# A change to a kernel

A Trainium2 kernel in raw Bass. Each change is traced through the code before it is run; then its result is given, and at the end why.

## The inputs

From the reference program:

~~~python
kernel_name = 'mk_xattn_ffn_d1_seqx_r2_27e98e'
~~~

The reference program's inputs, by name, type and shape:

~~~text
x: float32 [1, 4096, 512]
ctx_1024: float32 [1, 3202, 512]
L0_xattn_Wq: float32 [512, 512]
L0_xattn_bq: float32 [512]
L0_xattn_Wk: float32 [512, 512]
L0_xattn_bk: float32 [512]
L0_xattn_Wv: float32 [512, 512]
L0_xattn_bv: float32 [512]
L0_xattn_Wo: float32 [512, 512]
L0_xattn_bo: float32 [512]
L0_ffn_W_experts: float32 [8, 512, 512]
L0_ffn_b_experts: float32 [8, 512]
L0_ffn_W_router: float32 [8, 512]
L0_ffn_b_router: float32 [8]
~~~

## The kernel

This version passes the check below. Parts that the changes do not touch are left out, as marked.

~~~python
from contextlib import ExitStack
import concourse.bass as bass
from concourse import mybir
F32 = mybir.dt.float32
F32R = mybir.dt.float32r
U32 = mybir.dt.uint32
ROW = 516
RSTD_AT, SHIFT_AT, MIX_AT = 512, 513, 514
I32 = mybir.dt.int32
ALU = mybir.AluOpType
ACT = mybir.ActivationFunctionType
AX = mybir.AxisListType
ds = bass.ds
P = 128
CH = 512
EPS = 1e-5
HEADS, DH = 16, 32
HG = P // DH
# ... lines 19 to 32 left out
def build_program(nc, x, ctxT, Wq, bq, Wk, bk, Wv, bv, Wo, bo, WeT, be, WrT, br, out):
    L, D = x.shape
    S = ctxT.shape[1]
    KT = D // P
    NG = HEADS // HG
    NC = L // CH
    NSC = -(-S // CH)
    NT = -(-S // P)
    SP_ = NT * P
    LAST = S - (NT - 1) * P
    NE = br.shape[0]
    SCALE = float(DH) ** -0.5
    TPC = CH // P
    def dram(name, shape, dt):
        return nc.dram_tensor(name, shape, dt, kind="Internal").ap()
    kh_d = dram("kh_scratch", [P, NG, SP_], F32)
    kl_d = dram("kl_scratch", [P, NG, SP_], F32)
    v_d = dram("v_scratch", [P, NT, D], F32)
    qh_d = dram("qh_scratch", [P, NG, L], F32)
    ql_d = dram("ql_scratch", [P, NG, L], F32)
    shift_d = dram("shift_scratch", [HG, NG, L], F32)
    o_d = dram("o_scratch", [HEADS, P, KT, 2 * P], F32)
    table = dram("token_rows", [L, 2 * ROW], F32)
    ctx = ExitStack()
    with ctx:
        def sb(name, shape, dt, where=None):
            return (where or ctx).enter_context(nc.sbuf_tensor(name, shape, dt))
        def sem(name):
            return ctx.enter_context(nc.semaphore(name))
        psum = ctx.enter_context(nc.psum_tensor("psum", [P, 8, CH], F32))
        ident = sb("ident", [P, P], F32)
        ident_ready = sem("ident_ready")
        unbounded = sb("unbounded", [1, 1], I32)
# ... lines 66 to 71 stand in the diff
        wr = sb("wr", [P, KT, NE], F32)
        bo_pair = sb("bo_pair", [P, D + P], F32R)
        br_all = sb("br_all", [P, NE], F32)
        small_in = sem("small_in")
        wo_in = sem("wo_in")
        wo_hi_ready = sem("wo_hi_ready")
        wo_lo_ready = sem("wo_lo_ready")
        bo_high_ready = sem("bo_high_ready")
        o_stored = sem("o_stored")
        shared_rows = sb("shared_rows", [P, 4, CH], F32)
        last = last_results(sb, sem, dram, shared_rows, o_d, o_stored)
        q_st.append(until_slots.enter_context(nc.sbuf_tensor("q_st1", [P, HG, CH], F32R, side="right")))
        o_in = [sem(f"o_in{b}") for b in range(2)]
        attended_high = sem("attended_high")
        attended_low = sem("attended_low")
        wo_mm = sem("wo_mm")
        table_filled = sem("table_filled")
        attention(nc, ExitStack(), sb, sem, psum, unbounded, locals())
        routed_experts(nc, sb, sem, psum, ident, locals())
def projections(nc, mem, sb0, sem, psum, ident, ident_ready, unbounded, g):
    L, D, S, KT, NG, NC, NSC, NT, LAST, TPC = (g[n] for n in "L D S KT NG NC NSC NT LAST TPC".split())
    x, ctxT, kh_d, kl_d, v_d, qh_d, ql_d, shift_d, SCALE = (g[n] for n in "x ctxT kh_d kl_d v_d qh_d ql_d shift_d SCALE".split())
    last_w = S - (NSC - 1) * CH
    with mem:
# ... lines 96 to 106 left out
        o_hi = [sb(f"o_hi{b}", [P, NG, CH], F32R) for b in range(2)]
        o_lo = [sb(f"o_lo{b}", [P, NG, CH], F32R) for b in range(2)]
        v_sb = [sb(f"v_sb{b}", [P, TPC, D], F32) for b in range(2)]
        xn = [sb(f"xn{b}", [P, TPC, D], F32) for b in range(2)]
        stats = sb("stats", [P, TPC, 6], F32)
        mv = sb("mv", [P, TPC, 2], F32)
        var = sb("var", [P, TPC], F32)
        std = sb("std", [P, TPC], F32)
        rstd = sb("rstd", [P, TPC], F32)
        tmp = sb("tmp", [P, TPC], F32)
        squares = sb("squares", [P, NG, CH], F32R)
        of_head = sb("of_head", [P, NG, P], F32R)
        k_norms = sb("k_norms", [P, NSC], F32)
        q_norms = sb("q_norms", [P, NC], F32)
        k_norm = sb("k_norm", [P, 1], F32)
        q_norm = sb("q_norm", [P, 1], F32)
        norms = sb("norms", [P, 1], F32)
        widest = sb("widest", [1, 1], F32)
        bound = sb("bound", [1, 1], F32)
# ... lines 126 to 132 stand in the diff
        w_lo_ready = sem("w_lo_ready")
        wq_lo_ready = sem("wq_lo_ready")
        c_in = [sem(f"c_in{b}") for b in range(2)]
        first_in = [sem(f"first_in{k}") for k in range(KT)]
        first_hi = sem("first_hi")
        first_lo = sem("first_lo")
        x_in = [sem(f"x_in{b}") for b in range(2)]
        c_hi = sem("c_hi")
        c_lo = sem("c_lo")
        k_mm = sem("k_mm")
        v_mm = sem("v_mm")
        k_hi = sem("k_hi")
        k_lo = sem("k_lo")
        v_out = sem("v_out")
        k_stored = [sem(f"k_stored{b}") for b in range(2)]
        v_stored = [sem(f"v_stored{b}") for b in range(2)]
        ln_step = sem("ln_step")
        stats_ready = sem("stats_ready")
        stats_passed = sem("stats_passed")
        var_ready = sem("var_ready")
        std_ready = sem("std_ready")
        xn_ready = sem("xn_ready")
        x_turned = sem("x_turned")
        x_hi = sem("x_hi")
        x_lo = sem("x_lo")
        q_mm = sem("q_mm")
# ... lines 159 to 165 stand in the diff
        k_summed = sem("k_summed")
        q_summed = sem("q_summed")
        k_searched = sem("k_searched")
        q_searched = sem("q_searched")
        fold = sem("fold")
        norms_turned = sem("norms_turned")
        widest_ready = sem("widest_ready")
# ... lines 173 to 179 stand in the diff
        places = TPC // per_place
        pairs = (NSC - 1) // 2
        assert NSC % 2 == 1 and NC % 2 == 0 and HG * NG * NC == P
        K_SUM_BANK, Q_SUM_BANK = 0, 3
        LN_STEPS = TPC + 5
        half = NG // 2
        def q_chunks(eng, body):
            body(0, 0, 0)
            with eng.Fori(0, (NC - 4) // 2) as i:
                body(i * 2 + 1, 1, i)
                body(i * 2 + 2, 0, i + 1)
            for c in range(NC - 3, NC):
                body(c, c % 2, c // 2)
        def ahead(c, n):
            return not isinstance(c, int) or c + n < NC
        with nc.Block() as block:
            @block.sync
            def _(sp):
                def load_ctx(c, b, w):
# ... lines 199 to 209 left out
                sp.dma_start(bv_all[:], g["bv"].rearrange("(o n) -> o n", o=1).to_broadcast([P, D])).then_inc(bias_in, 16)
# ... lines 211 to 234 left out
                c = 2 * (pairs - 1)
                sp.wait_ge(c_hi, c + 1)
                sp.wait_ge(c_lo, c + 1)
                load_ctx(c + 2, 0, last_w)
                store_kv(c, 0, CH)
                store_kv(c + 1, 1, CH)
                store_kv(c + 2, 0, last_w)
                def store_q(c, b):
                    sp.wait_ge(q_hi, (c + 1) * NG)
                    sp.wait_ge(q_lo, (c + 1) * NG)
                    sp.dma_start(qh_d[:, :, ds(c * CH, CH)], o_hi[b][:].bitcast(F32)).then_inc(q_stored[b], 16)
                    sp.dma_start(ql_d[:, :, ds(c * CH, CH)], o_lo[b][:].bitcast(F32)).then_inc(q_stored[b], 16)
                def next_x(c, b):
                    sp.wait_ge(x_turned, (c - 1) * KT)
                    load_x(c, b)
                next_x(2, 0)
                with sp.Fori(0, (NC - 4) // 2) as i:
                    for b in range(2):
# ... lines 253 to 266 stand in the diff
                    sp.wait_ge(q_stored[b], 32 * (NC // 2))
            @block.gpsimd
            def _(pool):
                pool.memset(ident[:], 0.0).then_inc(ident_ready, 1)
                pool.wait_ge(ident_ready, 1)
                pool.affine_select(out=ident[:], in_=ident[:], compare_op=ALU.not_equal, fill=1.0,
                                   base=0, pattern=[[-1, P]], channel_multiplier=1).then_inc(ident_ready, 1)
                def square(c, b, w, hi, squared, summed):
                    for j in range(NG):
                        pool.wait_ge(hi, c * NG + (j + 1))
                        if j == 0 and summed is not None:
                            pool.wait_ge(*summed)
                        h = o_hi[b][:, j, 0:w].bitcast(F32)
                        pool.tensor_tensor(squares[:, j, 0:w], h, h, ALU.mult).then_inc(squared, 1)
                square(0, 0, CH, k_hi, k_squared, None)
                pool.wait_ge(w_in[2], 16)
                pool.wait_ge(w_hi_ready, 3)
                pool.tensor_tensor(w_lo[2][:], w_raw[2][:], w_hi[2][:].bitcast(F32), ALU.subtract).then_inc(wq_lo_ready, 1)
                with pool.Fori(0, pairs - 1) as i:
# ... lines 286 to 290 left out
                with pool.Fori(0, NC // 2 - 1) as i:
                    square(i * 2 + 1, 1, CH, q_hi, q_squared, (q_summed, i * 2 + 1))
                    square(i * 2 + 2, 0, CH, q_hi, q_squared, (q_summed, i * 2 + 2))
                square(NC - 1, 1, CH, q_hi, q_squared, (q_summed, NC - 1))
            @block.scalar
            def _(act):
                for k in range(KT):
                    last = k == KT - 1
                    act.wait_ge(first_in[k], 32)
                    act.activation(w_hi[0][:, k, :], w_raw[0][:, k, :], ACT.Copy).then_inc(w_hi_ready if last else first_hi, 1)
                    act.activation(a_hi[0][:, k, :], raw[0][:, k, :], ACT.Copy).then_inc(c_hi if last else first_hi, 1)
                def ctx_chunk(c, b, i, w):
                    act.wait_ge(c_in[b], 16 * (i + b))
                    act.wait_ge(v_mm, (c - 1) * TPC)
                    act.activation(a_hi[b][:, :, 0:w], raw[b][:, :, 0:w], ACT.Copy).then_inc(c_hi, 1)
# ... lines 306 to 312 left out
                act.activation(w_hi[1][:], w_raw[1][:], ACT.Copy).then_inc(w_hi_ready, 1)
                act.wait_ge(w_in[2], 16)
                act.activation(w_hi[2][:], w_raw[2][:], ACT.Copy).then_inc(w_hi_ready, 1)
# ... lines 316 to 329 left out
                def x_split(c, b):
                    for k in range(KT):
                        act.wait_ge(x_turned, c * KT + (k + 1))
                        act.activation(a_hi[b][:, k, :], psum[:, k, :], ACT.Copy).then_inc(x_hi, 1)
                def q_split(c, b, i, js):
                    if js.start == 0:
                        act.wait_ge(q_stored[b], i * 32)
                    for j in js:
                        act.wait_ge(q_mm, c * NG + (j + 1))
                        act.activation(o_hi[b][:, j, :], psum[:, 4 + j, :], ACT.Identity,
                                       bias=bq_col[:, j:j + 1]).then_inc(q_hi, 1)
                act.wait_ge(v_mm, (NSC - 1) * TPC + last_w // P + 1)
                for b in range(2):
                    act.wait_ge(k_stored[b], 32 * ((NSC + 1 - b) // 2))
                x_split(0, 0)
                x_stats(1)
                def q_chunk(c, b, i):
                    q_split(c, b, i, range(half))
                    if ahead(c, 1):
                        x_split(c + 1, 1 - b)
                    q_split(c, b, i, range(half, NG - 1))
                    if ahead(c, 2):
                        x_stats(c + 2)
                    q_split(c, b, i, range(NG - 1, NG))
                q_chunks(act, q_chunk)
# ... lines 355 to 361 stand in the diff
                    dve.wait_ge(w_hi_ready, n + 1)
                    dve.tensor_tensor(w_lo[n][:], w_raw[n][:], w_hi[n][:].bitcast(F32), ALU.subtract).then_inc(w_lo_ready, 1)
                def ctx_low(c, b, w):
                    dve.wait_ge(c_hi, c + 1)
                    dve.tensor_tensor(a_lo[b][:, :, 0:w], raw[b][:, :, 0:w], a_hi[b][:, :, 0:w].bitcast(F32),
                                      ALU.subtract).then_inc(c_lo, 1)
                def k_low(c, b, w):
                    for j in range(NG):
                        dve.wait_ge(k_hi, c * NG + (j + 1))
                        dve.scalar_tensor_tensor(out=o_lo[b][:, j, 0:w], in0=psum[:, j, 0:w], scalar=bk_col[:, j:j + 1],
                                                 in1=o_hi[b][:, j, 0:w].bitcast(F32), op0=ALU.add, op1=ALU.subtract).then_inc(k_lo, 1)
                def v_chunk(c, b, i, w):
                    dve.wait_ge(v_stored[b], i * 16)
                    for t in range(-(-w // P)):
                        n = min(P, w - t * P)
                        dve.wait_ge(v_mm, c * TPC + (t + 1))
                        dve.tensor_tensor(v_sb[b][0:n, t, :], psum[0:n, 4 + t, :], bv_all[0:n, :], ALU.add).then_inc(v_out, 1)
                        if t == min(1, w // P - 1):
                            search(k_norms, c, K_SUM_BANK, w, k_summed, k_searched)
# ... lines 381 to 392 left out
                for j in range(NG):
                    for h in range(HG):
                        dve.memset(of_head[h * DH:(h + 1) * DH, j, HG * j + h:HG * j + h + 1].bitcast(F32), 1.0).then_inc(selector, 1)
# ... lines 396 to 445 left out
                def q_search(c):
                    search(q_norms, c, Q_SUM_BANK, CH, q_summed, q_searched)
# ... lines 448 to 458 left out
                    if ahead(c, 2):
                        ln(c + 2, b, i + 1)
                    q_low(c, b, range(half, NG))
                q_chunks(dve, q_chunk)
                q_search(NC - 1)
                dve.wait_ge(k_searched, NSC)
                dve.wait_ge(q_searched, NC)
                dve.tensor_reduce(k_norm[:], k_norms[:], AX.X, ALU.max).then_inc(fold, 1)
                dve.tensor_reduce(q_norm[:], q_norms[:], AX.X, ALU.max).then_inc(fold, 1)
                dve.wait_ge(fold, 2)
                dve.tensor_tensor(norms[:], k_norm[:], q_norm[:], ALU.mult).then_inc(fold, 1)
                dve.wait_ge(norms_turned, 1)
                dve.tensor_reduce(widest[:], psum[0:1, K_SUM_BANK, 0:P], AX.X, ALU.max).then_inc(widest_ready, 1)
                dve.wait_ge(bound_ready, 1)
                dve.tensor_scalar(neg_bound[:], ones_row[:, 0:1].to_broadcast([1, CH]), bound[:], -1.0, ALU.mult, ALU.mult).then_inc(neg_ready, 1)
                dve.tensor_scalar(too_wide[:], bound[:], WIDEST / SCALE, None, ALU.is_le).then_inc(fold, 1)
                dve.wait_ge(fold, 4)
                dve.tensor_scalar(too_wide[:], too_wide[:], -1.0, 1.0, ALU.mult, ALU.add).then_inc(fold, 1)
# ... lines 477 to 482 stand in the diff
                    terms = [(k, a, b) for k in range(KT) for a, b in ((0, 0), (0, 1), (1, 0))]
                    for q, (k, a, b) in enumerate(terms):
                        mm = pe.matmul(psum[0:m, bank, 0:n], lhs[a](k), rhs[b](k), start=q == 0, stop=q == len(terms) - 1)
                    return mm
                def sum_squares(c, bank, w, squared, summed):
                    pe.wait_ge(squared, (c + 1) * NG)
                    for j in range(NG):
                        mm = pe.matmul(psum[:, bank, 0:w], of_head[:, j, :], squares[:, j, 0:w], start=j == 0, stop=j == NG - 1)
                    mm.then_inc(summed, 1)
                def k_products(c, b, w):
                    pe.wait_ge(k_searched, c)
                    pe.wait_ge(c_hi, c + 1)
                    pe.wait_ge(c_lo, c + 1)
                    pe.wait_ge(k_lo, c * NG)
                    for j in range(NG):
                        products(j, P, w, [lambda k, W=W: W[0][:, k, j * P:(j + 1) * P] for W in (w_hi, w_lo)],
                                 [lambda k, A=A: A[b][:, k, 0:w] for A in (a_hi, a_lo)]).then_inc(k_mm, 1)
                def v_products(c, b, w):
# ... lines 501 to 534 left out
                def turn(c, b):
                    pe.wait_ge(xn_ready, c + 1)
                    pe.wait_ge(x_lo, c * KT)
                    for k in range(KT):
                        if k == Q_SUM_BANK and not (isinstance(c, int) and c < 2):
# ... lines 540 to 558 left out
                def q_chunk(c, b, i):
                    q_products(c, b, range(half))
                    if not (isinstance(c, int) and c == 0):
                        sum_squares(c - 1, Q_SUM_BANK, CH, q_squared, q_summed)
# ... lines 563 to 566 left out
                pe.wait_ge(q_searched, NC - 1)
                sum_squares(NC - 1, Q_SUM_BANK, CH, q_squared, q_summed)
# ... lines 569 to 571 left out
                pe.matmul(psum[:, Q_SUM_BANK, :], ones_row[:], neg_bound[:], start=True, stop=True).then_inc(neg_spread, 1)
def last_results(sb, sem, dram, shared_rows, o_d, o_stored):
    recip, o_sb = shared_rows[:, 0, :], [shared_rows[:, 1 + b, :] for b in range(2)]
    spread = sb("spread", [P, CH // DH], F32)
    spread_inv = sb("spread_inv", [P, CH // DH], F32)
# ... lines 577 to 586 left out
def load_queries(sp, g, b, it, count):
    for r, src in enumerate((g["qh_d"], g["ql_d"], g["qh_d"])):
        sp.dma_start(g["q_st"][b][r * DH:(r + 1) * DH, :, :].bitcast(F32),
                     src.rearrange("(h d) j l -> d h (j l)", d=DH)[:, :, ds(it * CH, CH)]).then_inc(count, 16)
def load_shift(sp, g, b, it, count):
    sp.dma_start(g["q_st"][b][3 * DH:3 * DH + 1, :, :].bitcast(F32),
                 g["shift_d"].rearrange("(o h) j l -> o h (j l)", o=1)[:, :, ds(it * CH, CH)]).then_inc(count, 16)
def attended(q_st, head):
    return q_st[head % 2][:, 0:2].rearrange("p h n -> p (h n)").rearrange("p (k u r) -> p k u r", u=2, r=P)
def attended_parts(q_st, i):
    part = q_st[i % 2][:, 2:4].rearrange("p h n -> p (h n)").rearrange("p (a k r) -> p a k r", a=2, r=P)
    return part[:, 0], part[:, 1]
def load_attended(eng, g, head):
    eng.dma_start(attended(g["q_st"], head).bitcast(F32), g["o_d"][head].rearrange("p k (u r) -> p k u r", u=2)).then_inc(g["o_in"][head % 2], 16)
def split_attended_high(act, g, i):
# ... lines 602 to 604 left out
    act.activation(attended_parts(g["q_st"], i)[0], attended(g["q_st"], i // 2)[:, :, i % 2, :].bitcast(F32), ACT.Copy).then_inc(g["attended_high"], 1)
def split_attended_low(dve, g, i):
    hi, lo = attended_parts(g["q_st"], i)
    dve.wait_ge(g["attended_high"], i + 1)
    dve.tensor_tensor(lo, attended(g["q_st"], i // 2)[:, :, i % 2, :].bitcast(F32), hi.bitcast(F32), ALU.subtract).then_inc(g["attended_low"], 1)
def project_rows(pe, psum, g, i, bank):
    hi, lo = attended_parts(g["q_st"], i)
    NG, wo_hi, wo_lo = g["NG"], g["wo_hi"], g["wo_lo"]
# ... lines 613 to 619 left out
def store_result(eng, a, j, c):
    place = a["o_d"].rearrange("n (a d) k r -> n d a k r", d=DH)
    b, k = c % 2, c // 2
    for h in range(HG):
        eng.dma_start(place[ds(j * HG + h, 1), :, 2 * b:2 * b + 2, ds(k, 1), :].rearrange("o d a x r -> (o d) a (x r)"),
                      a["o_sb"][c % 2][h * DH:(h + 1) * DH, :].rearrange("p (a r) -> p a r", a=2)).then_inc(a["o_stored"], 16)
def spread_sums(pool, a, it):
    pool.wait_ge(a["sums_copied"], it + 1)
    pool.dma_start(a["sum_d"], a["recip"][0:P:DH, :]).then_inc(a["bounced"], 16)
    pool.wait_ge(a["bounced"], it * 32 + 16)
    pool.dma_start(a["spread"][:], a["sum_d"].rearrange("h (p f) -> (h p) f", p=DH)).then_inc(a["sums_spread"], 16)
def broadcast_inverses(pool, a, it):
    pool.wait_ge(a["inverted"], it + 1)
    pool.dma_start(a["inv_d"].rearrange("h (p f) -> (h p) f", p=DH), a["spread_inv"][:]).then_inc(a["bounced"], 16)
    pool.wait_ge(a["bounced"], it * 32 + 32)
    for h in range(HG):
        pool.dma_start(a["recip"][h * DH:(h + 1) * DH, :], a["inv_d"][h:h + 1, :].to_broadcast([DH, CH])).then_inc(a["inv_in"], 16)
# ... lines 637 to 644 left out
def attention(nc, mem, sb0, sem, psum, unbounded, g):
    S, SP_, NG, NC, NT, LAST, SCALE, D = (g[n] for n in "S SP_ NG NC NT LAST SCALE D".split())
    kh_d, kl_d, v_d, qh_d, ql_d, shift_d = (g[n] for n in "kh_d kl_d v_d qh_d ql_d shift_d".split())
    NIT = NG * NC
    NT = NT - 1
    REST = HG * LAST
    REST_ROWS = 2 * DH + REST
    NP = 2 * NT + 1
    ROWS = 3 * DH
    FILLS = 4
    ident = g["ident"]
    SH = ROWS
    O_BANK, SUM_BANK = 6, 7
    results = g["last"]
    TPC = CH // P
    STORES = HG * 16
    with mem:
# ... lines 662 to 664 left out
        q_st = [q[0:SH + 1] for q in g["q_st"]]
        v_st = sb("v_st", [P, NT, P], F32)
        ones = sb("ones", [P, DH], F32)
# ... lines 668 to 679 left out
        recip, o_sb = (results[n] for n in "recip o_sb".split())
        mx = sb("mx", [P, TPC, HG, 2], F32)
        mxx = sb("mxx", [P, HG, TPC], F32)
        neg = sb("neg", [P, HG, TPC], F32R)
        cuts = [0, *PIECE_ENDS, NT]
        pieces = [(a, b - a) for a, b in zip(cuts, cuts[1:])]
        K_PIECES = len(pieces)
        piece_of = {a: n for n, (a, _) in enumerate(pieces)}
        filled = sem("filled")
        rows_filled = sem("rows_filled")
        rest_v_stage = sem("rest_v_stage")
        rest_high = sem("rest_high")
        rest_ready = sem("rest_ready")
        rest_used = sem("rest_used")
        ma_k_in = sem("ma_k_in")
        ma_q_in = sem("ma_q_in")
        ma_mm = sem("ma_mm")
        ma_max = sem("ma_max")
# ... lines 698 to 704 stand in the diff
        s_ready = sem("s_ready")
        exp_done = sem("exp_done")
        pv_done = sem("pv_done")
        added = sem("added")
        sums_ready, sums_copied, o_final, o_left = (results[n] for n in "sums_ready sums_copied o_final o_left".split())
        small_in, wo_in, wo_hi_ready, wo_lo_ready, o_stored = (
            g[n] for n in "small_in wo_in wo_hi_ready wo_lo_ready o_stored".split())
        wo_hi, wo_lo, wr, bo_pair, br_all = (g[n] for n in "wo_hi wo_lo wr bo_pair br_all".split())
        bo_high_ready = g["bo_high_ready"]
        def load_k(sp, j, first, n, count):
            for r, src in enumerate((kh_d, kh_d, kl_d)):
                sp.dma_start(k_st[r * DH:(r + 1) * DH, :, first:first + n].bitcast(F32),
                             src[:, ds(j, 1), first:first + n].rearrange("(h d) o s -> d (h o) s", d=DH)).then_inc(count, 16)
        assert NP % S_RING == 0 and LAST == 2
        def place(t, half):
            n = 2 * t + half
            return n + (n >= REST_PAIR)
        def pair(n):
# ... lines 723 to 736 left out
        with nc.Block() as block:
            @block.gpsimd
            def _(pool):
                fill_rows(pool, (0, HG // 2), rows_filled)
                pool.wait_ge(rows_filled, K_PIECES)
                pool.memset(bo_pair[:, D:].bitcast(F32), 0.0).then_inc(rows_filled, 1)
                pool.wait_ge(rows_filled, K_PIECES + 1)
                for r in (0, DH):
                    pool.memset(bo_pair[r:r + 1, D:].bitcast(F32), 1.0).then_inc(rows_filled, 1)
                pool.wait_ge(rows_filled, K_PIECES + 3)
                pool.wait_ge(wo_hi_ready, 1)
                pool.tensor_tensor(wo_lo, wo_raw[:], wo_hi.bitcast(F32), ALU.subtract).then_inc(wo_lo_ready, 1)
                pool.wait_ge(wo_lo_ready, 1)
                def divide(it):
                    spread_sums(pool, results, it)
                    broadcast_inverses(pool, results, it)
                for it in range(NIT - 1):
                    divide(it)
                    if it == 1:
                        pool.wait_ge(bo_high_ready, 1)
                        pool.tensor_tensor(bo_pair[DH:2 * DH, 0:D], bo_raw[DH:2 * DH, :], bo_pair[DH:2 * DH, 0:D].bitcast(F32), ALU.subtract).then_inc(wo_lo_ready, 1)
# ... lines 758 to 763 stand in the diff
                        with sp.Fori(0, NC) as c:
                            sp.wait_ge(ma_mm, j * (NC * TPC * HG * 2) + c * (TPC * HG * 2))
                            load_queries(sp, g, 0, j * NC + c, ma_q_in)
                            sp.wait_ge(ma_neg, j * NC + c + 1)
                            for h in range(HG):
                                sp.dma_start(shift_d[h, ds(j, 1), ds(c * CH, CH)].rearrange("o (t p) -> p (o t)", p=P),
                                             neg[:, h, :].bitcast(F32), allow_slow_non_contiguous=True).then_inc(ma_stored, 16)
                    sp.wait_ge(ma_stored, NIT * HG * 16)
                    load_queries(sp, g, 0, 0, ma_q_in)
                    load_shift(sp, g, 0, 0, ma_q_in)
                def queries(it, b):
                    load_queries(sp, g, b, it, q_in[b])
                    load_shift(sp, g, b, it, q_in[b])
                def keys(j, before, n):
                    a, m = pieces[n]
                    if before is not None:
                        sp.wait_ge(s_ready, before * NP + place(a + m - 1, 1) + 1)
                    sp.wait_ge(k_in[n % 2], 48 * (arrivals(j, n) - 1))
# ... lines 782 to 788 left out
                def result(it):
                    j, c = divmod(it, NC)
                    sp.wait_ge(o_final, it + 1)
                    store_result(sp, results, j, c)
                def step(it):
                    j, c = divmod(it, NC)
                    reload = c == NC - 1 and j + 1 < NG
                    if reload:
                        for n in range(K_PIECES - 1):
                            keys(j + 1, it, n)
                            values(j + 1, it, n)
                    if it > 0:
                        result(it - 1)
                    if reload:
                        keys(j + 1, it, K_PIECES - 1)
                    if it + 2 < NIT:
                        sp.wait_ge(s_ready, (it + 1) * NP)
                        queries(it + 2, it % 2)
                    if reload:
                        values(j + 1, it, K_PIECES - 1)
                keys(0, None, 0)
                for n in range(K_PIECES):
# ... lines 811 to 816 stand in the diff
                    for h in range(HG):
                        sp.dma_start(rest_raw[o + h * LAST:o + (h + 1) * LAST, :, h * DH:(h + 1) * DH],
                                     v_d[0:LAST, NT, :].rearrange("p (j x) -> p j x", j=NG)[:, :, h * DH:(h + 1) * DH]).then_inc(wo_in, 16)
                sp.dma_start(wo_raw[:], g["Wo"].rearrange("(j p) n -> p j n", p=P)).then_inc(wo_in, 16)
                sp.dma_start(wr[:], g["WrT"].rearrange("(k p) e -> p k e", p=P)).then_inc(small_in, 16)
                sp.dma_start(bo_raw[:], g["bo"].rearrange("(o n) -> o n", o=1).to_broadcast(list(bo_raw.shape))).then_inc(small_in, 16)
                sp.dma_start(br_all[:], g["br"].rearrange("(o n) -> o n", o=1).to_broadcast(list(br_all.shape))).then_inc(small_in, 16)
                sp.dma_start(g["table"][:, ROW:ROW + D], g["x"]).then_inc(g["table_filled"], 16)
                sp.dma_start(g["table"][:, ROW + D:2 * ROW], g["x"][:, 0:ROW - D]).then_inc(g["table_filled"], 16)
                for it in range(NIT - 1):
                    step(it)
                sp.wait_ge(s_ready, (NIT - 1) * NP)
                load_attended(sp, g, 0)
                step(NIT - 1)
                sp.wait_ge(s_ready, NIT * NP)
                load_attended(sp, g, 1)
                sp.wait_ge(o_stored, (NIT - 1) * STORES)
                sp.wait_ge(g["table_filled"], 32)
            @block.scalar
            def _(act):
                act.preload_act_table(ACT.Exp)
                def fetch(it):
# ... lines 839 to 841 left out
                    act.activation(o_sb[it % 2], psum[:, O_BANK, :], ACT.Copy).then_inc(o_left, 1)
                def copy_sums(it):
# ... lines 844 to 846 left out
                    act.activation(recip, psum[:, SUM_BANK, :], ACT.Copy).then_inc(sums_copied, 1)
                def step(it):
                    first = isinstance(it, int) and it == 0
                    for n in range(NP):
# ... lines 851 to 858 left out
                        if first and n == NP // 3:
                            act.wait_ge(wo_in, 16 * (3 * HG + 1))
                            act.activation(wo_hi, wo_raw[:], ACT.Copy).then_inc(wo_hi_ready, 1)
                            act.wait_ge(rest_v_stage, 3)
                            act.activation(rest_v[:], rest_raw[:], ACT.Copy).then_inc(rest_v_stage, 1)
                        if it == 1 and n == NP // 3:
                            act.wait_ge(small_in, 48)
                            act.activation(bo_pair[:, 0:D], bo_raw[:], ACT.Copy).then_inc(bo_high_ready, 1)
                        if n == REST_PAIR + 2:
# ... lines 868 to 870 left out
                            act.activation(rest_split[:], rest_probs[:], ACT.Copy).then_inc(rest_high, 1)
# ... lines 872 to 889 left out
            def _(dve):
# ... lines 891 to 896 left out
                for o in (0, DH):
                    dve.tensor_tensor(rest_mask[o:o + REST, :].rearrange("p (h d) -> p h d", d=DH),
                                      ident[o:o + REST, o:o + REST:2].unsqueeze(2).to_broadcast([REST, HG, DH]),
                                      ident[o:o + REST, o + 1:o + REST:2].unsqueeze(2).to_broadcast([REST, HG, DH]), ALU.add).then_inc(rest_v_stage, 1)
# ... lines 901 to 934 left out
                def step(it):
                    for k in range(adds):
                        if k == REST_KEYS_AT and it % NC == 0:
                            dve.wait_ge(filled, FILLS)
                            dve.wait_ge(k_in[(K_PIECES - 1) % 2], 48 * arrivals(it // NC, K_PIECES - 1))
# ... lines 940 to 942 left out
                            for o in (0, DH, 2 * DH):
                                dve.tensor_copy(rest_places(o), k_st[:, :, S - LAST:S])
                        if k == REST_LOW_AT:
                            dve.wait_ge(rest_high, it + 1)
                            dve.tensor_tensor(rest_split[DH:DH + REST, :], rest_probs[DH:DH + REST, :],
                                              rest_split[DH:DH + REST, :].bitcast(F32), ALU.subtract).then_inc(rest_ready, 1)
                        if k == REST_LOW_AT and it == 0:
                            dve.wait_ge(rest_v_stage, 4)
                            dve.tensor_tensor(rest_v[2 * DH:], rest_raw[2 * DH:], rest_v[2 * DH:].bitcast(F32), ALU.subtract).then_inc(rest_v_stage, 1)
# ... lines 952 to 965 left out
            def _(pe):
                with pe.If(pe.value_load(unbounded[0:1, 0:1], min_val=0, max_val=1) == 1):
                    with pe.Fori(0, NG) as j:
                        with pe.Fori(0, NC) as c:
                            it = j * NC + c
                            pe.wait_ge(ma_k_in, (j + 1) * 48)
                            pe.wait_ge(ma_q_in, (it + 1) * 48)
                            k = 0
                            for t in range(TPC):
                                for h in range(HG):
                                    for half in range(2):
                                        if k >= 2:
                                            pe.wait_ge(ma_max, it * (TPC * HG * 2) + (k - 1))
                                        elif k == 0:
                                            pe.wait_ge(ma_max, it * (TPC * HG * 2))
                                        k += 1
                                        for b in range(4 * half, min(4 * half + 4, -(-S // CH))):
                                            w = min(CH, S - b * CH)
                                            mm = pe.matmul(psum[:, b, 0:w], q_st[0][0:ROWS, h, t * P:(t + 1) * P],
                                                           k_st[0:ROWS, h, b * CH:b * CH + w], start=True, stop=True)
                                        mm.then_inc(ma_mm, 1)
                    pe.wait_ge(ma_q_in, (NIT * 3 + 4) * 16)
# ... lines 988 to 994 stand in the diff
                            pe.wait_ge(rows_filled, piece_of[t] + 1)
                            pe.wait_ge(filled, FILLS + piece_of[t] + 1)
                    slot = n % S_RING
                    if it * NP + n >= S_RING:
                        pe.wait_ge(exp_done, it * NP + n + 1 - S_RING)
                    if n == REST_PAIR:
                        if it % NC == 0:
                            pe.wait_ge(added, it * adds + REST_KEYS_AT + 1)
                        for h in range(HG):
                            mm = nc.tensor.matmul(psum[0:REST_ROWS, 2 * slot, :], rest_k[:, h * REST_ROWS:(h + 1) * REST_ROWS],
                                                  q_st[b][:, h, :], start=h == 0, stop=h == HG - 1)
                        mm.then_inc(s_ready, 1)
                        return
                    for h in (2 * half, 2 * half + 1):
                        mm = nc.tensor.matmul(psum[:, 2 * slot + h % 2, :], k_st[:, h, t * P:(t + 1) * P],
                                              q_st[b][:, h, :], start=True, stop=True)
                    mm.then_inc(s_ready, 1)
                def burst_end(t):
# ... lines 1013 to 1015 left out
                def weigh_rest(it):
# ... lines 1017 to 1019 left out
                    nc.tensor.matmul(psum[:, O_BANK, :], rest_v[:, it // NC, :], rest_split[:], start=False, stop=False)
                    pe.wait_ge(sums_copied, it)
                    nc.tensor.matmul(psum[:, SUM_BANK, :], rest_ones[:], rest_split[:], start=True, stop=False).then_inc(rest_used, 1)
                def over_keys(bank, lhs, rhs, start, stop):
                    for h in range(HG):
                        mm = nc.tensor.matmul(psum[h * DH:(h + 1) * DH, bank, :], lhs(h), rhs(h), start=start, stop=stop)
                    return mm
                def weigh(it, t):
                    if t in piece_of:
                        n = piece_of[t]
                        pe.wait_ge(v_in[n % 2], 16 * arrivals(it // NC, n))
# ... lines 1031 to 1034 left out
                    over_keys(O_BANK, lambda h: v_st[:, t, h * DH:(h + 1) * DH], lambda h: probs[:, p, h, :], t == 0,
# ... lines 1036 to 1066 left out
def routed_experts(nc, sb, sem, psum, ident, g):
    L, D, KT, NE = (g[n] for n in "L D KT NE".split())
# ... lines 1069 to 1075 left out
    before = sb("picked_before", [P, NTL + 1, K, NE], F32R)
# ... lines 1077 to 1090 left out
def route_tokens(nc, mem, sb0, sem, psum, ident, g, h):
    D, KT, NG, NE = (g[n] for n in "D KT NG NE".split())
    x, WeT, wr, br_all = (g[n] for n in "x WeT wr br_all".split())
    small_in, results, psum_sums = g["small_in"], g["last"], psum[:, 7, :]
    LAST = (HEADS // HG) * (g["L"] // CH) - 1
    STORES = HG * 16
    NTL, K, table, we_hi, we_lo, picked, before, mix = (h[n] for n in "NTL K table we_hi we_lo picked before mix".split())
    lane, number, own, rows_stored = (h[n] for n in "lane number own rows_stored".split())
# ... lines 1099 to 1102 left out
    ROUTE, SHARE, SCALE, CHOOSE, COUNT, EXPS, WEIGHTS = 6, 7, 5, 8, 10, 10, 11
# ... lines 1104 to 1108 left out
    with mem:
# ... lines 1110 to 1116 left out
        wr_wide = sb("wr_wide", [P, KT, DH], F32)
# ... lines 1118 to 1162 left out
        with nc.Block() as block:
# ... lines 1164 to 1206 left out
            def _(act):
                def split_high(n):
                    k, e = piece(n)
                    act.wait_ge(we_in[n % RING], 16 * (n // RING + 1))
                    act.activation(we_hi[:, k, e, :], we_raw[n % RING][:], ACT.Copy).then_inc(we_hi_ready, 1)
# ... lines 1212 to 1216 left out
                def copy_turned(i):
# ... lines 1218 to 1221 left out
                    act.activation(turned_rows[:, :, u * P:(u + 1) * P], psum[:, T_BANK + i % 2, :].rearrange("p (k n) -> p k n", k=KT),
                                   ACT.Copy).then_inc(copied, 1)
                def copy_parts(q):
# ... lines 1225 to 1227 left out
                    act.activation(parts[:], psum[:, PART_BANK, :], ACT.Copy).then_inc(parts_copied, 1)
# ... lines 1229 to 1259 left out
            def _(dve):
# ... lines 1261 to 1292 left out
                def choose(q):
                    r = rows[q % 2]
                    dve.wait_ge(rows_ready, q + 1)
                    step(dve.tensor_tensor(of_shift[:], r[:, :, SHIFT_AT:SHIFT_AT + 1].to_broadcast([P, G4, NE]),
                                           wr_sums[:].unsqueeze(1).to_broadcast([P, G4, NE]), ALU.mult))
                    step(dve.tensor_tensor(of_shift[:], of_shift[:], br_all[:].unsqueeze(1).to_broadcast([P, G4, NE]), ALU.add))
                    dve.wait_ge(routed, 1 + q + 1)
                    step(dve.tensor_tensor(logits[:], psum[:, R_BANK, 0:G4 * NE].rearrange("p (u e) -> p u e", u=G4),
                                           r[:, :, RSTD_AT:RSTD_AT + 1].to_broadcast([P, G4, NE]), ALU.mult))
# ... lines 1302 to 1307 left out
                    dve.tensor_tensor(below[:], top[:], top[:, :, 0:1].to_broadcast([P, G4, 8]), ALU.subtract).then_inc(below_ready, 1)
                def count(q):
# ... lines 1310 to 1315 left out
                    step(dve.tensor_tensor(picked[:, q * G4:(q + 1) * G4], number[:].unsqueeze(1).unsqueeze(1).to_broadcast([P, G4, K, NE]),
                                           at[:].unsqueeze(3).to_broadcast([P, G4, K, NE]), ALU.is_equal))
                    for u in range(q * G4, (q + 1) * G4):
                        step(dve.tensor_tensor(before[:, u + 1], before[:, u].bitcast(F32), picked[:, u].bitcast(F32), ALU.add))
                def weights(q):
# ... lines 1321 to 1323 left out
                    dve.tensor_tensor(mix[:, q * G4:(q + 1) * G4, :], below[:, :, 0:K], total[:].unsqueeze(2).to_broadcast([P, G4, K]),
                                      ALU.mult).then_inc(mix_ready, 1)
                def beside(i):
# ... lines 1327 to 1336 left out
                    if i == 2:
                        step(dve.tensor_tensor(fold[:], ident[:, 0:NE], ident[:, DH:DH + NE], ALU.add))
                        for k in range(2, KT):
                            ins = dve.tensor_tensor(fold[:], fold[:], ident[:, k * DH:k * DH + NE], ALU.add)
# ... lines 1341 to 1372 left out
            def _(pe):
# ... lines 1374 to 1385 left out
                def route(q):
# ... lines 1387 to 1391 left out
                    for k in range(KT):
                        mm = pe.matmul(psum[k * DH:(k + 1) * DH, PART_BANK, :], wr_wide[:, k, :], turned_rows[:, k, :], start=True, stop=True)
# ... lines 1394 to 1417 left out
def mix_experts(nc, mem, sb0, sem, psum, ident, g, h):
    D, KT, NE, L, out = (g[n] for n in "D KT NE L out".split())
    NTL, K, NS, table, we_hi, we_lo, picked, before, mix = (h[n] for n in "NTL K NS table we_hi we_lo picked before mix".split())
    lane, own, mix_stored = (h[n] for n in "lane own mix_stored".split())
# ... lines 1422 to 1434 left out
    with mem:
# ... lines 1436 to 1457 left out
        earlier, all_ones = (wo[:, b, 3, D - P:D] for b in range(2))
# ... lines 1459 to 1487 left out
        with nc.Block() as block:
            @block.sync
            def _(sp):
                for e in range(NE):
                    sp.dma_start(be_all[:, e, :], g["be"][e:e + 1, :].to_broadcast([P, D])).then_inc(be_in, 16)
# ... lines 1493 to 1545 left out
            def _(act):
# ... lines 1547 to 1553 left out
                def high(s):
# ... lines 1555 to 1557 left out
                    act.activation(x_hi[s % 2], psum[:, T_BANK + s % 2, :].rearrange("p (k n) -> p k n", k=KT), ACT.Copy).then_inc(xh_done, 1)
                act.wait_ge(counted, 4)
                for b in range(HOLD):
                    act.activation(hold[b][:, 0:ROW].rearrange("p (u n) -> p u n", u=G4),
                                   h["lane_wide"][:].unsqueeze(1).to_broadcast([P, G4, P + 1]), ACT.Copy, scale=0.0).then_inc(counted, 1)
# ... lines 1563 to 1572 left out
            def _(dve):
# ... lines 1574 to 1578 left out
                def mark_tiles(k, q):
# ... lines 1580 to 1583 left out
                    dve.tensor_tensor(at_tile[m % 2], lane[:, 0:NSE].unsqueeze(1).to_broadcast([P, G4, NSE]),
                                      tile_of[:, us, k:k + 1].to_broadcast([P, G4, NSE]), ALU.is_equal).then_inc(marked, 1)
# ... lines 1586 to 1640 left out
                step(dve.tensor_tensor(place.rearrange(flat), psum[:, RANK_BANK, :].rearrange("p (i c) -> p i c", i=NTL),
                                       base[:].rearrange("p k e -> p (k e)").unsqueeze(1).to_broadcast([P, NTL, K * NE]), ALU.add))
# ... lines 1643 to 1654 left out
                for k in range(K):
                    step(dve.tensor_tensor(passed, ends[0:1, k, 4:].unsqueeze(1).to_broadcast([1, NS, NE]),
                                           lane[0:1, 0:NS].unsqueeze(2).to_broadcast([1, NS, NE]), ALU.is_le))
# ... lines 1658 to 1722 left out
def kernel(x, ctx_1024, L0_xattn_Wq, L0_xattn_bq, L0_xattn_Wk, L0_xattn_bk, L0_xattn_Wv, L0_xattn_bv,
# ... lines 1724 to 1738 left out
    for name, a in zip(_DRAM, laid_out):
        a = np.ascontiguousarray(a)
        arrays[f"in_{name}"] = a
        aps.append(nc.dram_tensor(f"in_{name}", a.shape, mybir.dt.from_np(a.dtype), kind="ExternalInput").ap())
# ... lines 1743 to 1746 left out
~~~

## The check

Each version is built for the chip and then run in the instruction-level simulator with its race detector on. The run must end, and the outputs must be finite and agree with the reference within bounds. A version can fail by a data race, a semaphore race, a deadlock, NaN or inf, wrong values, a read of memory that it has not written, or a refusal by the build. The simulator fills memory that was never written with NaN and refuses most reads of bytes that still belong to an earlier tile.

## Change 1, to the kernel above

~~~diff
--- before.py
+++ after.py
@@ -66,6 +66,8 @@
         until_slots = ExitStack()
         q_st = [until_slots.enter_context(nc.sbuf_tensor("q_st0", [P, HG, CH], F32R, side="right"))]
         q_in = [sem(f"q_in{b}") for b in range(2)]
+        first_shift_set = sem("first_shift_set")
+        shift_stored = sem("shift_stored")
         projections(nc, ExitStack(), sb, sem, psum, ident, ident_ready, unbounded, locals())
         wo = sb("wo", [P, 2, NG, D], F32R)
         wo_hi, wo_lo = wo[:, 0], wo[:, 1]
@@ -126,7 +128,8 @@
         too_wide = sb("too_wide", [1, 1], F32)
         ones_row = sb("ones_row", [1, P], F32)
         neg_bound = sb("neg_bound", [1, CH], F32)
-        neg_rows = squares[:, 0, :]
+        first_shift = g["q_st"][0][3 * DH:3 * DH + 1]
+        q_in, first_shift_set, shift_stored = g["q_in"], g["first_shift_set"], g["shift_stored"]
         w_in = {n: sem(f"w_in_{'kvq'[n]}") for n in (1, 2)}
         bias_in = sem("bias_in")
         w_hi_ready = sem("w_hi_ready")
@@ -159,7 +162,6 @@
         q_hi = sem("q_hi")
         q_lo = sem("q_lo")
         q_stored = [sem(f"q_stored{b}") for b in range(2)]
-        shift_stored = sem("shift_stored")
         selector = sem("selector")
         k_squared = sem("k_squared")
         q_squared = sem("q_squared")
@@ -173,7 +175,6 @@
         bound_ready = sem("bound_ready")
         neg_ready = sem("neg_bound_ready")
         neg_spread = sem("neg_bound_spread")
-        neg_rows_ready = sem("neg_rows_ready")
         ctx_v = ctxT.rearrange("(k p) s -> p k s", p=P)
         x_v = x.rearrange("(u p s) d -> p s u d", p=P, s=HEADS)
         per_place = L // HEADS // P
@@ -253,14 +254,10 @@
                         next_x(i * 2 + (b + 3), 1 - b)
                         store_q(i * 2 + b, b)
                 next_x(NC - 1, 1)
+                sp.wait_ge(q_stored[0], 32)
+                load_queries(sp, g, 0, 0, q_in[0])
                 for c in range(NC - 4, NC):
                     store_q(c, c % 2)
-                sp.wait_ge(q_stored[0], 32)
-                load_queries(sp, g, 0, 0, g["q_in"][0])
-                sp.wait_ge(neg_rows_ready, 1)
-                sp.dma_start(shift_d.rearrange("g j (c n) -> (g j c) n", n=CH), neg_rows.bitcast(F32)).then_inc(shift_stored, 16)
-                sp.wait_ge(shift_stored, 16)
-                load_shift(sp, g, 0, 0, g["q_in"][0])
                 for b in range(2):
                     sp.wait_ge(k_stored[b], 32 * ((NSC + 1 - b) // 2))
                     sp.wait_ge(v_stored[b], 16 * ((NSC + 1 - b) // 2 + (1 - b)))
@@ -355,7 +352,10 @@
                 act.wait_ge(widest_ready, 1)
                 act.activation(bound[:], widest[:], ACT.Sqrt, scale=SLACK).then_inc(bound_ready, 1)
                 act.wait_ge(neg_spread, 1)
-                act.activation(neg_rows, psum[:, Q_SUM_BANK, :], ACT.Copy).then_inc(neg_rows_ready, 1)
+                act.activation(first_shift[:, 0, :], psum[3 * DH:3 * DH + 1, Q_SUM_BANK, :], ACT.Copy).then_inc(first_shift_set, 1)
+                act.wait_ge(first_shift_set, 1)
+                act.dma_start(shift_d.rearrange("(o g) j (c n) -> o (g j c) n", o=1, n=CH),
+                              first_shift[:, 0:1, :].bitcast(F32).to_broadcast([1, HG * NG * NC, CH])).then_inc(shift_stored, 16)
             @block.vector
             def _(dve):
                 def w_low(n):
@@ -477,6 +477,8 @@
                 dve.wait_ge(fold, 5)
                 dve.tensor_copy(unbounded[:], too_wide[:]).then_inc(fold, 1)
                 dve.wait_ge(fold, 6)
+                dve.wait_ge(first_shift_set, 1)
+                dve.tensor_copy(first_shift[:, 1:HG, :], first_shift[:, 0:1, :].bitcast(F32).to_broadcast([1, HG - 1, CH])).then_inc(first_shift_set, 1)
             @block.tensor
             def _(pe):
                 def products(bank, m, n, lhs, rhs):
@@ -698,7 +700,7 @@
         ma_neg = sem("ma_neg")
         ma_fold = sem("ma_fold")
         ma_stored = sem("ma_stored")
-        q_in = g["q_in"]
+        q_in, first_shift_set, shift_stored = (g[n] for n in "q_in first_shift_set shift_stored".split())
         k_in = [sem(f"k_in{b}") for b in range(2)]
         v_in = [sem(f"v_in{b}") for b in range(2)]
         odd_summed = sem("odd_summed")
@@ -758,6 +760,8 @@
             @block.sync
             def _(sp):
                 with sp.If(sp.value_load(unbounded[0:1, 0:1], min_val=0, max_val=1) == 1):
+                    sp.wait_ge(q_in[0], 48)
+                    sp.wait_ge(shift_stored, 16)
                     with sp.Fori(0, NG) as j:
                         sp.wait_ge(ma_mm, j * (NC * TPC * HG * 2))
                         load_k(sp, j, 0, S, ma_k_in)
@@ -811,6 +815,7 @@
                     if n > 0:
                         keys(0, None, n)
                     values(0, None, n)
+                sp.wait_ge(shift_stored, 16)
                 queries(1, 1)
                 sp.wait_ge(filled, FILLS)
                 for o in (0, DH, 2 * DH):
@@ -988,7 +993,9 @@
                 def scores(it, n):
                     b, (t, half) = it % 2, pair(n)
                     if n == 0:
-                        pe.wait_ge(q_in[b], (it // 2 + 1) * 64)
+                        pe.wait_ge(q_in[b], (it // 2 + 1) * 64 - (16 if b == 0 else 0))
+                        if it == 0:
+                            pe.wait_ge(first_shift_set, 2)
                     if t in piece_of and half == 0 and n != REST_PAIR:
                         pe.wait_ge(k_in[piece_of[t] % 2], 48 * arrivals(it // NC, piece_of[t]))
                         if it == 0:
~~~

### Trace

1. The hunks in order:
- `build_program`: adds `first_shift_set` and `shift_stored` before `projections`.
- `projections`: drops `neg_rows` (a view of `squares`). Adds `first_shift`, partition 96 of `q_st0`, shape [1, 4, 512].
- Semaphore lists: the local `shift_stored` and `neg_rows_ready` go.
- sync: `load_queries` into `q_st[0]` moves ahead of the last four `store_q`. The shift store and `load_shift` go.
- scalar: copies one PSUM row of bank 3 into `first_shift[:, 0, :]`, then issues the broadcast DMA to `shift_d`.
- vector: copies h=0 into h=1..3.
- attention: fetches both semaphores from `g`. The sync `If` gains waits on `q_in[0]` and `shift_stored`.
- attention sync: adds `shift_stored` before `queries(1, 1)`.
- tensor: the `q_in[0]` target drops by 16, and `first_shift_set` 2 is waited for at it=0.

2. Sizes. HEADS=16 and HG=4, so NG=4. The assertion `HG * NG * NC == P` gives NC=8, L=4096 and NIT=32. `3 * DH` is 96.

3. Names. Both semaphores are made before `projections(..., locals())`, so `g` holds them there and in `attention`. `q_st` has one element at that call, and `g["q_st"][0]` is that one. The semaphore count is unchanged: one added, `neg_rows_ready` gone, `shift_stored` moved. SBUF does not grow.

4. Can the early `load_queries` read chunk 0 before it is stored? The sync loop runs `sp.Fori(0, (NC - 4) // 2)`, two trips, storing chunks 0 to 3. Each `store_q` adds 32 to `q_stored[b]`. The wait is `q_stored[0]` >= 32. Could chunk 2's increments fill that count? The store of chunk 2 waits for its `q_hi`, and `q_split(2, 0, 1, ...)` waits for `q_stored[0]` >= 32 before writing `o_hi[0]`. So chunk 2 adds nothing until chunk 0 has landed in full. The wait is exact.

5. Does the load collide with stores 4 to 7, now issued after it? It reads j=0, columns 0 to 511 of `qh_d` and `ql_d`. The stores write columns 2048 to 4095 of each j. These bytes are disjoint. Its destination is partitions 0 to 95 of `q_st0`, a separate allocation held on the right side, while `first_shift` is partition 96. No wait in the load depends on a later sync instruction, so the queue does not lock.

6. The scalar copy. The matmul `ones_row[:]` by `neg_bound[:]` fills all 128 partitions of bank 3 with the same row, and `neg_spread` 1 is waited for. The copy is psum[96:97, 3, :] to SBUF partition 96, [1, 512] on both sides. ScalarE may read PSUM, and start 96 is a quadrant start. The output is F32R, as the old `neg_rows` was through `squares`, so the rounding is the same.

7. The scalar DMA. `act.wait_ge(first_shift_set, 1)` stands between the activation and the DMA, so the read sees completed data. The source is [1, 1, 512] broadcast to [1, 128, 512]. The destination `(o g) j (c n) -> o (g j c) n` gives [1, 128, 512], contiguous over `shift_d`: 4·4·8 rows of 512. The source repeats, which the Trainium skill's DMA page allows; the destination names each element once. The step of 0 stays inside partition 96. All of `shift_d` is written with the same values as before.

8. The vector copy. The output is h=1..3 and the input h=0, both on partition 96, [1, 3, 512], with F32 read and F32R written. It waits for `first_shift_set` 1, so it is ordered after ScalarE's write. Bytes read and written are disjoint, and the scalar DMA reads only h=0. There is one SBUF tensor input, so no mixed-quadrant pair arises. Rounding an already rounded value leaves it unchanged.

9. Could a wait on `first_shift_set` be met by the wrong increment? The vector increment follows its own wait for 1, so value 1 can come only from ScalarE and value 2 only from VectorE. Is there a cycle? VectorE issues `neg_ready` before its new wait; TensorE then raises `neg_spread`; ScalarE then raises `first_shift_set`. No link points backwards.

10. First scores. PE waits for `q_in[0]` >= 64-16 = 48, the three loads of chunk 0, then `first_shift_set` >= 2, which covers all four h parts of row 96. This stands at n == 0, before any score matmul, and also covers ScalarE's read of bank 3, formerly covered through the shift DMA.

11. Later counts. For it=2, b=0: 48+64 = 112, and the formula gives 2·64-16 = 112. For it=30: 16·64-16 = 1008 = 48+15·64. For b=1: it=1 needs 64, with four DMAs from `queries(1, 1)`; it=31 needs 1024 = 16·64. All agree. The loads for it=2 start after `s_ready` reaches NP, hence after PE has passed 48.

12. Who reads `shift_d`, and who overwrites row 96 next? `queries(1, 1)` is preceded by `sp.wait_ge(shift_stored, 16)`, so the read is ordered after the scalar DMA. The next write to row 96 is `queries(2, 0)` on the same sync queue, after that wait and after all scores of it=0. The scalar DMA's read of h=0 is therefore finished.

13. The `unbounded` branch. Sync waits for `q_in[0]` 48 and `shift_stored` 16 before overwriting `q_st[0]` or `shift_d`. Its `load_shift` overwrites row 96. Is the vector copy to h=1..3 ordered before that? Sync has no direct wait on `first_shift_set` 2; the copy is issued in the preceding Block, and this load follows the whole `ma_*` exchange, whose vector part is left out. The order there rests on the Block boundary or unseen lines. At the end of the branch PE waits for the `ma_q_in` total, and after the branch for `first_shift_set` 2, already reached. The branch runs only if the bound exceeds `WIDEST / SCALE`.

14. Removed waits. The old sync wait for `neg_rows_ready` protected the read of `squares`, which no longer takes part. The old `shift_stored` wait reappears at both consumers.

15. Weighing. Counts, shapes, values and the order on the ordinary path all close. The riskiest new access is PE's first read of row 96, written by two engines in the preceding Block; `pe.wait_ge(first_shift_set, 2)` closes it. The residue is the vector copy against the branch's `load_shift`, on a path for exceptional bounds. A pass is the forecast.

Verdict before the run: it passes the check (chance of passing: 88 in 100).

### Result

The version passed the check.

## Why change 1 passed

A near version failed with a data race:

~~~text
PsumBankConflict: PSUM bank conflict (core 0): Activation READ(psum) and the earlier DVE READ(psum) both use PSUM bank 3, partitions 96-127, and nothing orders them: the earlier instruction is DVE instruction #319 and engine Activation is only synchronized with DVE instructions through #315.
Prior Instruction I-1267 : DVE TensorCopy wait:S[neg_bound_spread]>=1 out=[dt.float32r@q_st0_set+197632:[[2048, 1], [1, 1024]]] in=[dt.float32@psum_set+394752:[[4096, 1], [0, 2], [1, 512]]]  update:S[first_shift_set]++1
[cut]
~~~

From that version to this one:

~~~diff
--- before.py
+++ after.py
@@ -353,7 +353,6 @@
                 act.activation(bound[:], widest[:], ACT.Sqrt, scale=SLACK).then_inc(bound_ready, 1)
                 act.wait_ge(neg_spread, 1)
-                spread_bound = psum[3 * DH:3 * DH + 1, Q_SUM_BANK, :].unsqueeze(1)
-                act.activation(first_shift[:, 0:2, :], spread_bound.to_broadcast([1, 2, CH]), ACT.Copy).then_inc(first_shift_set, 1)
-                act.wait_ge(first_shift_set, 2)
+                act.activation(first_shift[:, 0, :], psum[3 * DH:3 * DH + 1, Q_SUM_BANK, :], ACT.Copy).then_inc(first_shift_set, 1)
+                act.wait_ge(first_shift_set, 1)
                 act.dma_start(shift_d.rearrange("(o g) j (c n) -> o (g j c) n", o=1, n=CH),
                               first_shift[:, 0:1, :].bitcast(F32).to_broadcast([1, HG * NG * NC, CH])).then_inc(shift_stored, 16)
@@ -479,7 +478,6 @@
                 dve.tensor_copy(unbounded[:], too_wide[:]).then_inc(fold, 1)
                 dve.wait_ge(fold, 6)
-                dve.wait_ge(neg_spread, 1)
-                spread_bound = psum[3 * DH:3 * DH + 1, Q_SUM_BANK, :].unsqueeze(1)
-                dve.tensor_copy(first_shift[:, 2:4, :], spread_bound.to_broadcast([1, 2, CH])).then_inc(first_shift_set, 1)
+                dve.wait_ge(first_shift_set, 1)
+                dve.tensor_copy(first_shift[:, 1:HG, :], first_shift[:, 0:1, :].bitcast(F32).to_broadcast([1, HG - 1, CH])).then_inc(first_shift_set, 1)
             @block.tensor
             def _(pe):
~~~

VectorE must fill `first_shift[:, 1:HG, :]` with a row that originates in PSUM bank 3, which ScalarE reads at the same stage. Here only ScalarE touches the bank, through `psum[3 * DH:3 * DH + 1, Q_SUM_BANK, :]`. VectorE takes its input from SBUF, `first_shift[:, 0:1, :]`, after `dve.wait_ge(first_shift_set, 1)`, which the activation itself raises. PE waits for `first_shift_set` 2 before the first scores.

The near version let both engines start on `neg_spread` >= 1 and read bank 3, partition 96. Its message names the VectorE TensorCopy #319, with that wait and with `psum_set` as input, and ScalarE synchronised only through #315. The message gives the other access only as an Activation READ of bank 3. It is the `spread_bound` activation: #315 is the `neg_bound` instruction, four before #319, which is as far as `neg_spread` orders ScalarE, and any ScalarE read after its wait for `first_shift_set` 2 would be ordered behind #319. ScalarE's later wait for `first_shift_set` 2 stood after its own read, so it could not order the pair.

The deciding rule is in the message, and the Trainium skill's PSUM page agrees: two engines on one bank and quadrant collide, two reads included. The page reports error 1004 and wrong data on trn2. The near version on a chip: not run.

The trace in hindsight. Step 8 decided it: the VectorE copy takes its input from SBUF and waits for `first_shift_set` 1. Step 6 put the bank 3 read on ScalarE, and step 10 covered that read before the scores. Step 10 put the bank question for ScalarE against TensorE, but the trace never put it for ScalarE against VectorE, so that hazard is closed by its facts and not by a test. The recounted targets 48, 112, 1008, 64 and 1024 hold. Step 13 rested on left-out vector lines and the Block boundary for the `unbounded` branch. The pass settles the ordinary path; whether the run took that branch is not shown. It settles nothing about the chip.

To carry over. When a copy out of PSUM is divided between ScalarE and VectorE, check that their accesses to the same bank and quadrant are ordered, even when both only read; a shared wait on the producing matmul does not order them.
